# A change to a kernel

A Trainium2 kernel in raw Bass. Each change is traced through the code before it is run; then its result is given, and at the end why.

## The inputs

From the reference program:

~~~python
kernel_name = 'mk_decoder_postln_d1_seqx_r8_951b7f'
~~~

The reference program's inputs, by name, type and shape:

~~~text
x: float32 [32, 64, 256]
ctx_512: float32 [32, 64, 64]
L0_attn_Wq: float32 [256, 256]
L0_attn_Wk: float32 [256, 256]
L0_attn_Wv: float32 [256, 256]
L0_attn_Wg: float32 [256, 256]
L0_attn_Wp: float32 [256, 256]
L0_xattn_Wq: float32 [2048, 256]
L0_xattn_w_kc_q: float32 [16, 128, 192]
L0_xattn_w_kc_kv: float32 [16, 128, 64]
L0_xattn_W_qr: float32 [16, 192, 64]
L0_xattn_W_kr: float32 [16, 64, 64]
L0_xattn_Wo: float32 [256, 2048]
L0_ffn_gate_weight: float32 [32, 256]
L0_ffn_gate_up_proj: float32 [32, 192, 256]
L0_ffn_down_proj: float32 [32, 256, 96]
L0_ffn_layer_alpha: float32 []
~~~

## The kernel

This version passes the check below. Parts that the changes do not touch are left out, as marked.

~~~python
from contextlib import ExitStack
import numpy as np
import concourse.bass as bass
from concourse import mybir
F32 = mybir.dt.float32
F32R = mybir.dt.float32r
I32 = mybir.dt.int32
ALU = mybir.AluOpType
ACT = mybir.ActivationFunctionType
AX = mybir.AxisListType.X
P = 128
D = 256
KC = D // P
SEQ = 64
TOKENS = 32 * SEQ
TILES = 4
BT = TILES * P
BLOCKS = TOKENS // BT
SEQS = BT // SEQ
PAIRS = 8
# ... lines 21 to 23 left out
EXPERTS = 32
# ... lines 25 to 28 left out
ROWS = GROUP * INTER // P
# ... lines 30 to 35 left out
def build(nc, a, out, c_dram):
    ctx = ExitStack()
    sb = lambda stack, name, shape, dt=F32: stack.enter_context(nc.sbuf_tensor(name, shape, dt))
    sem = lambda name: ctx.enter_context(nc.semaphore(name))
    x2T_all = sb(ctx, "x2T_all", [P, KC, TOKENS])
    c_all = sb(ctx, "c_all", [P, BLOCKS * TILES, EXPERTS])
    ident = sb(ctx, "ident", [P, P])
    att = ExitStack()
    w_hi = sb(att, "w_hi", [P, 4, KC, D], F32R)
    w_lo = sb(att, "w_lo", [P, 4, KC, D], F32R)
# ... lines 46 to 48 left out
    ropeq = sb(att, "ropeq", [P, 6, SEQ])
    ropek = sb(att, "ropek", [P, 2, DC])
    mask = sb(att, "mask", [P, P])
    wp = sb(att, "wp", [P, KC, D])
    xb = sb(att, "xb", [P, TILES, D])
    xn = sb(att, "xn", [P, TILES, D])
# ... lines 55 to 59 left out
    u_w = sb(att, "u_w", [P, PAIRS, D])
# ... lines 61 to 66 left out
    x1 = sb(att, "x1", [P, TILES, D])
# ... lines 68 to 72 left out
    stats = sb(att, "stats", [P, TILES, 6])
    rt = sb(att, "rt", [P, 4, TILES, EXPERTS])
    top = sb(att, "top", [P, TILES, TOPK])
    rs = sb(att, "rs", [P, 8, TILES])
# ... lines 77 to 79 left out
    mx = small[:, 24:56].rearrange("p (k h) -> p k h", h=16)
    sm = small[:, 56:88].rearrange("p (k h) -> p k h", h=16)
    neg = small[:, 88:89]
    qT, kT, gT = qkgv[:, 0:2], qkgv[:, 2:4], qkgv[:, 4:6]
    v = qkgv[:, 6:8].rearrange("p a (t d) -> p (a t) d", d=D)
# ... lines 85 to 95 left out
    raw_w = [prod[:, i, :].rearrange("p (c n) -> p c n", n=D) for i in range(2, 6)]
    att.close()
    ffn = ExitStack()
    f_raw = sb(ffn, "f_raw", [P, 2, KC * 2 * GW + ROWS * D])
    f_hi = sb(ffn, "f_hi", [P, 2, KC * 2 * GW + ROWS * D], F32R)
    f_lo = sb(ffn, "f_lo", [P, 2, KC * 2 * GW + ROWS * D], F32R)
    cT = sb(ffn, "cT", [P, TOKENS])
    cb = sb(ffn, "cb", [P, 2, TOKENS])
    y_hi = sb(ffn, "y_hi", [P, KC, TOKENS], F32R)
    y_lo = sb(ffn, "y_lo", [P, KC, TOKENS], F32R)
    sg = sb(ffn, "sg", [P, 2, BT])
    su = sb(ffn, "su", [P, 2, BT])
    hc = sb(ffn, "hc", [P, 2, BT])
    h_hi = sb(ffn, "h_hi", [P, 3, BT], F32R)
    h_lo = sb(ffn, "h_lo", [P, 3, BT], F32R)
# ... lines 111 to 116 stand in the diff
    acc = x2T_all
    GU = KC * 2 * GW
    def gate_up(w, kc, gu, j):
        o = (kc * 2 + gu) * GW + j * P
        return w[:, o:o + P]
    def down(w, j, m):
        o = GU + j * D + m * P
        return w[:, o:o + P]
    ps = ctx.enter_context(nc.psum_tensor("ps", [P, 8, 512], F32))
    bank = lambda i: ps[:, i, :]
    LOGITS = ps[:, 7, KC * P:KC * P + TILES * EXPERTS]
    LAST_LOGITS = ps[:, 4, 0:TILES * EXPERTS]
# ... lines 129 to 151 left out
    s_q, s_rp, s_rope = sem("q_big_in_psum"), sem("rope_products_ready"), sem("roped_ready")
    s_qr, s_lq = sem("latent_q_in_psum"), sem("latent_q_ready")
    s_sc, s_sub, s_exp, s_nrm = sem("xscores_in_psum"), sem("shifted_ready"), sem("exp_ready"), sem("weights_ready")
# ... lines 155 to 163 left out
    s_fload = [sem("even_expert_weights_loaded"), sem("odd_expert_weights_loaded")]
    s_fhi, s_flo = sem("expert_weights_hi"), sem("expert_weights_lo")
    s_ctp, s_cT, s_cdram = sem("cT_in_psum"), sem("cT_ready"), sem("cT_stored")
    s_cb = [[sem(f"routing_rows_{w}_{n}_loaded") for n in range(BLOCKS)] for w in range(2)]
    s_yhi, s_ylo = sem("y_hi_ready"), sem("y_lo_ready")
    s_g, s_up = sem("gate_in_psum"), sem("up_in_psum")
# ... lines 170 to 176 stand in the diff
        def step(self, ins):
            ins.then_inc(self.s, 1)
            self.n += 1
            return self.n
        def need(self, n=None):
            self.eng.wait_ge(self.s, self.n if n is None else n)
        def restart(self):
            self.need()
            self.eng.sem_clear(self.s)
            self.n = 0
    def split_matmuls(pe, dst, l_hi, l_lo, r_hi, r_lo, first, last, check=False):
        pe.matmul(dst, l_hi, r_hi, start=first, stop=False, skip_group_check=check)
        pe.matmul(dst, l_hi, r_lo, start=False, stop=False, skip_group_check=check)
        return pe.matmul(dst, l_lo, r_hi, start=False, stop=last, skip_group_check=check)
    def rsqrt(dve, own, value, y, t):
        own.need()
        own.step(dve.tensor_scalar(y.bitcast(I32), value.bitcast(I32), -0.5, RSQRT_SEED, ALU.mult, ALU.add))
        for _ in range(4):
            own.need()
            own.step(dve.tensor_tensor(t, y, y, ALU.mult))
            own.need()
            own.step(dve.scalar_tensor_tensor(out=t, in0=t, scalar=-0.5, in1=value, op0=ALU.mult, op1=ALU.mult))
            own.need()
            own.step(dve.scalar_tensor_tensor(out=y, in0=t, scalar=1.5, in1=y, op0=ALU.add, op1=ALU.mult))
    STEPS = 2 * BLOCKS * ROWS
    NB = 2 * BLOCKS
    def place(k):
        return k // (BLOCKS * ROWS) % 2, k // ROWS % BLOCKS, k % ROWS
    cols = lambda n: slice(n * BT, (n + 1) * BT)
    def over_groups(eng, body):
        body(0, True, False)
        with eng.Fori(0, GROUPS // 2 - 2) as i:
            body(i + 1, False, False)
        body(GROUPS // 2 - 1, False, True)
    C_BANKS = (6, 7, 5, 4)
    def turn_c(pe, n):
        if n == LAST:
            pe.wait_ge(s_c, BLOCKS)
        else:
            pe.wait_ge(s_kept, 32 * LAST + 1)
        for t in range(TILES):
            src = rt[:, 3, t, :] if n == LAST else c_all[:, TILES * n + t, :]
            mm = pe.transpose(ps[0:EXPERTS, C_BANKS[n], t * P:(t + 1) * P], src, ident[:])
        mm.then_inc(s_ctp, 1)
    def cT_out(act, n):
        act.wait_ge(s_q, 24 * BLOCKS)
        act.wait_ge(s_ctp, n + 1)
        act.activation(cT[0:EXPERTS, cols(n)], ps[0:EXPERTS, C_BANKS[n], :], ACT.Copy).then_inc(s_cT, 1)
    def y_hi_out(act, n):
        src = x2T[:] if n == LAST else x2T_all[:, :, cols(n)]
        if n == LAST:
            act.wait_ge(s_x2T, 4 * BLOCKS)
        else:
            act.wait_ge(s_q, 24 * BLOCKS)
            act.wait_ge(s_kept, 32 * LAST + 1)
        act.activation(y_hi[:, :, cols(n)], src, ACT.Copy).then_inc(s_yhi, 1)
    def y_lo_out(pool, n):
        src = x2T[:] if n == LAST else x2T_all[:, :, cols(n)]
        pool.wait_ge(s_yhi, n + 1)
        pool.tensor_tensor(y_lo[:, :, cols(n)], src, y_hi[:, :, cols(n)].bitcast(F32), ALU.subtract).then_inc(s_ylo, 1)
    def f_hi_out(act, w, part):
        s = slice(part * 768, (part + 1) * 768)
        act.activation(f_hi[:, w, s], f_raw[:, w, s], ACT.Copy).then_inc(s_fhi, 1)
# ... lines 240 to 247 stand in the diff
            def hi(k):
                act.wait_ge(s_hc, base + k + 1)
                if not first or k >= 3:
                    act.wait_ge(s_d, base + k - 2)
                act.activation(h_hi[:, k % 3], hc[:, k % 2], ACT.Copy).then_inc(s_hhi, 1)
            for k in range(STEPS):
                act.wait_ge(s_g, base + k + 1)
                if not first or k >= 2:
                    act.wait_ge(s_su, base + k - 1)
                act.activation(sg[:, k % 2], bank(2 * (k % 2)), ACT.Silu).then_inc(s_sg, 1)
                if not first or k >= 1:
                    hi(k - 1)
                if first and k == X2_STEP:
                    x2T_out(LAST, 2, 7)
                    x2T_out(LAST, 3, 5)
                if first and k == LOGITS_STEP:
                    act.wait_ge(s_lsub, BLOCKS)
                    act.activation(rt[:, 1], rt[:, 0], ACT.Exp).then_inc(s_lexp, 1)
                if first and k == 3:
                    y_hi_out(act, LAST)
                if first and k == TURN_C:
                    cT_out(act, LAST)
                if 4 <= k < 7:
                    if k == 4:
                        act.wait_ge(s_fload[1], it * 32 + 32)
                    f_hi_out(act, 1, k - 4)
                if 14 <= k < 17 and not last:
                    if k == 14:
# ... lines 276 to 283 stand in the diff
        def body(it, first, last):
# ... lines 285 to 290 stand in the diff
            sp.dma_start(f_raw[:, w, 0:GU], a["L0_ffn_gate_up_proj"][g]).then_inc(s_fload[w], 16)
            sp.dma_start(f_raw[:, w, GU:], a["L0_ffn_down_proj"][g]).then_inc(s_fload[w], 16)
        def load_c(w, g, n):
            rows = c_dram[g, :, cols(n)].unsqueeze(1).broadcast_to((GROUP, SHARE, BT))
            sp.dma_start(cb[:, w, cols(n)], rows).then_inc(s_cb[w][n], 16)
        def store_c(n):
# ... lines 297 to 301 left out
        sp.wait_ge(s_qr, PAIRS * BLOCKS)
        sp.wait_ge(s_q, 24 * BLOCKS)
        sp.wait_ge(s_kept, 32 * LAST + 1)
        load(0, 0)
        load(1, 1)
        for n in range(LAST):
            store_c(n)
        keep_x2(LAST)
        store_c(LAST)
        with sp.Fori(0, GROUPS // 2 - 1) as it:
            for w in range(2):
                sp.wait_ge(s_flo, 2 * it + w + 1)
                load(w, 2 * it + w + 2)
            for w in range(2):
                for n in range(BLOCKS):
                    sp.wait_ge(s_hc, it * STEPS + w * (STEPS // 2) + ROWS * (n + 1))
                    load_c(w, 2 * it + w + 2, n)
        for n in range(BLOCKS):
# ... lines 320 to 327 stand in the diff
            f = FINAL_BANKS[n]
            y = ps[:, f:f + 2, :].rearrange("p k (t d) -> p (k t) d", d=D)
            own.need()
            if part == 0:
# ... lines 332 to 356 stand in the diff
                    dve.wait_ge(s_kept, 32 * LAST + 17)
                dve.wait_ge(s_d, base + ROWS * (nb + 1))
                dve.wait_ge(s_acc, it * NB + nb + 1)
                dve.tensor_tensor(acc[:, :, cols(n)], acc[:, :, cols(n)], ps[:, 6:8, :], ALU.add).then_inc(s_acc, 1)
            for k in range(STEPS):
                if (k - 5) % ROWS == 0 and (not first or k >= 5):
                    accumulate((k - 5) // ROWS)
                w, n, j = place(k)
                dve.wait_ge(s_sg, base + k + 1)
                dve.wait_ge(s_up, base + k + 1)
                dve.tensor_tensor(su[:, k % 2], sg[:, k % 2], bank(2 * (k % 2) + 1), ALU.mult).then_inc(s_su, 1)
                if j == 0:
# ... lines 369 to 390 stand in the diff
            base = it * STEPS
            def up(k):
                w, n, j = place(k)
                f = 2 * (k % 2)
                if k % (STEPS // 2) == 0:
                    pe.wait_ge(s_fhi, 3 * (2 * it + w) + 3)
                    pe.wait_ge(s_flo, 2 * it + w + 1)
# ... lines 398 to 404 stand in the diff
                    pe.wait_ge(s_su, base + k - 1)
                for gu, s in ((0, s_g), (1, s_up)):
                    for kc in range(KC):
                        mm = split_matmuls(pe, bank(f + gu), gate_up(f_hi[:, w], kc, gu, j), gate_up(f_lo[:, w], kc, gu, j),
                                           y_hi[:, kc, cols(n)], y_lo[:, kc, cols(n)], kc == 0, kc == KC - 1)
                    mm.then_inc(s, 1)
            def dn(k):
                w, n, j = place(k)
                pe.wait_ge(s_hlo, base + k + 1)
                if first and k == 0:
                    pe.wait_ge(s_r2, 4 * BLOCKS)
                    pe.wait_ge(s_x2T, 4 * BLOCKS)
                if j == 0:
                    pe.wait_ge(s_acc, it * NB + k // ROWS + 1)
                for m in range(KC):
                    mm = split_matmuls(pe, bank(6 + m), down(f_hi[:, w], j, m), down(f_lo[:, w], j, m),
                                       h_hi[:, k % 3], h_lo[:, k % 3], j == 0, j == ROWS - 1)
                mm.then_inc(s_d, 1)
            def turn_out(n):
                pe.wait_ge(s_acc, GROUPS * BLOCKS - BLOCKS + n + 2)
                if n == 1:
                    pe.wait_ge(s_res, TILES)
                if n >= 2:
                    pe.wait_ge(s_su, GROUPS * BLOCKS * ROWS + n - LAST)
                f = FINAL_BANKS[n]
                for t in range(TILES):
                    for m in range(KC):
                        c = n * BT + t * P
                        mm = pe.transpose(ps[:, f + t // 2, (t % 2) * D + m * P:(t % 2) * D + (m + 1) * P],
                                          acc[:, m, c:c + P], ident[:])
                mm.then_inc(s_ft, 1)
            for k in range(STEPS):
                up(k)
                if not first or k >= 2:
                    dn(k - 2)
                if first and k == X2_STEP:
                    pe.wait_ge(s_x2T, 4 * BLOCKS - 2)
                    turn_x2(LAST, 2, 7)
                    pe.wait_ge(s_ct, 8 * BLOCKS)
                    turn_x2(LAST, 3, 5)
                if first and k == LOGITS_STEP:
                    logits(LAST, LAST_LOGITS)
                if first and k == TURN_C:
                    turn_c(pe, LAST)
                if last and k == FINAL_STEP:
                    turn_out(0)
                if last and k == FINAL_STEP + 3:
                    turn_out(1)
            if last:
                dn(STEPS - 2)
                turn_out(2)
                dn(STEPS - 1)
# ... lines 457 to 459 left out
    LAST = BLOCKS - 1
    def over_blocks(eng, linear, pairs, cross):
        linear(0)
        pairs(0, False, True)
        with eng.Fori(0, LAST - 1) as b:
            cross(b, True)
            pairs(b + 1, True, True)
        cross(LAST - 1, True)
        pairs(LAST, True, False)
        cross(LAST, False)
    @block.sync
    def _(sp):
# ... lines 472 to 504 left out
        def keep_c(b):
            sp.wait_ge(s_c, b + 1)
            sp.dma_start(c_all[:, bass.ts(b, TILES), :], rt[:, 3, :, :]).then_inc(s_kept, 16)
# ... lines 508 to 524 left out
    def _(pool):
# ... lines 526 to 530 left out
        def rope_kv(b):
            pool.wait_ge(s_kv, 32 * b + 32)
            for lo, src in ((0, 32), (32, 0)):
                sink = ropek[:, 1, lo:lo + 32].unsqueeze(1).broadcast_to((P, SEQS, 32))
                pool.tensor_tensor(kt[:, :, lo:lo + 32], kv[:, :, src:src + 32], sink, ALU.mult).then_inc(s_kprod, 1)
            pool.wait_ge(s_kprod, 3 * b + 2)
            pool.tensor_tensor(kv[:], kv[:], cosk, ALU.mult).then_inc(s_kprod, 1)
        def diagonal(b):
            pool.wait_ge(s_kprod, 3 * b + 3)
            for h in range(2):
# ... lines 541 to 543 left out
                pool.tensor_tensor(bd[r, :, 64 * h:64 * h + 64], kv[r], kt[r], ALU.add).then_inc(s_bd, 1)
# ... lines 545 to 548 left out
        def pairs(b, later, following):
            if later:
                pool.wait_ge(s_uo, 4 * b)
            for p in range(PAIRS):
                for k in range(3):
                    pool.wait_ge(s_rp, 24 * b + 3 * p + k + 1)
                    if p >= 2 and k == 0:
                        pool.wait_ge(s_qr, 8 * b + p - 1)
                    pool.tensor_tensor(roped[:, p % 2, k], prod[:, 2 * k], prod[:, 2 * k + 1], ALU.add)\
                        .then_inc(s_rope, 1)
        def cross(b, following):
# ... lines 560 to 563 left out
            else:
                for n in range(LAST):
# ... lines 566 to 571 left out
    def _(act):
        def squares(b):
            act.wait_ge(s_xb, 16 * b + 16)
            for t in range(TILES):
                act.activation(xn[:, t], xb[:, t], ACT.Square, accum_out=ss[:, t:t + 1]).then_inc(s_ss, 1)
        def xT_hi_out(b, m, s_in, s_done):
            act.wait_ge(s_in, 2 * b + m + 1)
            act.activation(xT_hi[:, m], bank((6, 7)[m]), ACT.Copy).then_inc(s_done, 1)
        def tanh(b, i):
            act.wait_ge(s_pj, 8 * b + i + 1)
            act.activation(qkgv[:, (0, 1, 2, 3, 6, 7, 4, 5)[i]], bank(6 + i % 2), ACT.Tanh, scale=0.5).then_inc(s_th, 1)
        def x2T_out(b, t, f):
# ... lines 584 to 586 left out
            act.activation(x2T[:, :, t * P:(t + 1) * P],
                           ps[:, f, 0:KC * P].rearrange("p (c s) -> p c s", c=KC), ACT.Copy).then_inc(s_x2T, 1)
        def bdT_out(b, i):
            act.wait_ge(s_bdt, 2 * b + i + 1)
            act.activation(bdT[:, 4 * i:4 * i + 4, :].rearrange("p s n -> p (s n)"), bank(6 + i), ACT.Copy)\
                .then_inc(s_bdT, 1)
        def a_hi_out(k):
            p, kc = k // KC, k % KC
            act.wait_ge(s_aps, k + 1)
            act.activation(a_hi[:, kc, p, :], ps[:, k % 4, 0:384], ACT.Copy).then_inc(s_ahi, 1)
        def linear(b):
# ... lines 598 to 605 left out
            for p in range(PAIRS):
                act.wait_ge(s_mps, p + 1)
                act.activation(m_w[:, p, :], ps[:, 4 + p % 2, 0:384], ACT.Copy).then_inc(s_m, 1)
# ... lines 609 to 612 left out
            for p in range(PAIRS):
                act.wait_ge(s_ups, p + 1)
                act.activation(u_w[:, p, :], ps[:, 4 + p % 2, 0:D], ACT.Copy).then_inc(s_u, 1)
# ... lines 616 to 621 left out
        def pairs(b, later, following):
# ... lines 623 to 627 left out
            for p in range(PAIRS):
                act.wait_ge(s_qr, 8 * b + p + 1)
                act.activation(lq[:, p], bank(6 + p % 2), ACT.Copy).then_inc(s_lq, 1)
                if later and p == 0:
                    x2T_out(b - 1, 3, 7)
                    act.activation(x1[:], xn[:], ACT.Copy).then_inc(s_x1c, 1)
                    act.wait_ge(s_lsub, b)
                    act.activation(rt[:, 1], rt[:, 0], ACT.Exp).then_inc(s_lexp, 1)
                if following and p == 1:
                    act.wait_ge(s_x1c, b + 1)
                    squares(b + 1)
# ... lines 639 to 646 stand in the diff
                    .then_inc(s_at, 1)
            def context(t):
                for h in range(2):
                    act.wait_ge(s_av, 8 * b + 2 * t + h + 1)
                    act.activation(ct[:, :, 64 * h:64 * h + 64], bank(4 + h).rearrange("p (r s) -> p r s", s=SEQ),
                                   ACT.Copy).then_inc(s_ct, 1)
            xout = lambda t: x2T_out(b, t, 5 if following else 7)
            if following:
# ... lines 655 to 674 left out
                xout(0)
                turned(3)
                xout(1)
                context(3)
                xT_hi_out(n, 0, s_x1t, s_x1hi)
                xT_hi_out(n, 1, s_x1t, s_x1hi)
# ... lines 681 to 690 stand in the diff
                expo(2)
                turned(1)
                context(1)
                act.wait_ge(s_fload[0], 32)
                f_hi_out(act, 0, 0)
                expo(3)
# ... lines 697 to 709 left out
    def _(dve):
        own = Own(dve, s_own_v)
        bc = lambda x, n: x.unsqueeze(2).broadcast_to((P, x.shape[1], n))
        def norm_rows(src, t0, n, s_done):
            for t in range(t0, t0 + n):
                own.step(dve.bn_stats(stats[:, t, :], src[:, t]))
            own.need()
            for t in range(t0, t0 + n):
                own.step(dve.bn_aggr(mv[:, t, :], stats[:, t, :]))
            own.need()
            val, y, w = (nt[:, k, t0:t0 + n] for k in range(3))
            own.step(dve.tensor_scalar(val, mv[:, t0:t0 + n, 1], LN_EPS, None, ALU.add))
            rsqrt(dve, own, val, y, w)
            own.need()
            for t in range(t0, t0 + n):
                dve.tensor_scalar(src[:, t], src[:, t], mv[:, t, 0:1], nt[:, 1, t:t + 1], ALU.subtract, ALU.mult)\
                    .then_inc(s_done, 1)
        def rms(b):
            dve.wait_ge(s_ss, 4 * b + 4)
            own.need()
            own.step(dve.tensor_scalar(nt[:, 0], ss, 1.0 / D, RMS_EPS, ALU.mult, ALU.add))
            rsqrt(dve, own, nt[:, 0], nt[:, 1], nt[:, 2])
            own.need()
            for t in range(TILES):
                dve.tensor_scalar(xn[:, t], xb[:, t], nt[:, 1, t:t + 1], None, ALU.mult).then_inc(s_xn, 1)
        def xT_lo_out(b, m, s_in, s_done):
            dve.wait_ge(s_in, 2 * b + m + 1)
            dve.tensor_tensor(xT_lo[:, m], bank(6 + m), xT_hi[:, m].bitcast(F32), ALU.subtract).then_inc(s_done, 1)
        def silu(b, i):
            dve.wait_ge(s_th, 8 * b + i + 1)
            dst = qkgv[:, (0, 1, 2, 3, 6, 7)[i]]
            dve.scalar_tensor_tensor(out=dst, in0=dst, scalar=1.0, in1=bank(6 + i % 2), op0=ALU.add, op1=ALU.mult)\
                .then_inc(s_pa, 1)
        def masked(b):
            dve.wait_ge(s_st, b + 1)
            dve.tensor_tensor(st[:].rearrange("p (t n) -> p t n", n=P), bank(6).rearrange("p (t n) -> p t n", n=P),
                              mask[:].unsqueeze(1).broadcast_to((P, TILES, P)), ALU.mult).then_inc(s_sm, 1)
        def gated(b, m):
            dve.wait_ge(s_ot, 2 * b + m + 1)
            dve.scalar_tensor_tensor(out=gT[:, m], in0=gT[:, m], scalar=1.0, in1=bank((7, 6)[m]),
                                     op0=ALU.add, op1=ALU.mult).then_inc(s_og, 1)
        def residual1(b, i):
            dve.wait_ge(s_y, 2 * b + i + 1)
            dve.scalar_tensor_tensor(
                out=xn[:, 2 * i:2 * i + 2], in0=bank(7 - i).rearrange("p (t n) -> p t n", n=D), scalar=1.0 / 16,
                in1=xb[:, 2 * i:2 * i + 2], op0=ALU.mult, op1=ALU.add).then_inc(s_r1, 1)
        def norm1(b):
            dve.wait_ge(s_r1, 2 * b + 2)
            own.need()
            norm_rows(xn, 0, TILES, s_x1)
        def a_lo_out(k):
            p, kc = k // KC, k % KC
            dve.wait_ge(s_ahi, k + 1)
            dve.tensor_tensor(a_lo[:, kc, p, :], ps[:, k % 4, 0:384], a_hi[:, kc, p, :].bitcast(F32), ALU.subtract)\
                .then_inc(s_alo, 1)
        def linear(b):
            rms(b)
            dve.wait_ge(s_raw0, 64)
            for i in range(4):
                dve.wait_ge(s_whi, i + 1)
                dve.tensor_tensor(w_lo[:, i], raw_w[i], w_hi[:, i].bitcast(F32), ALU.subtract).then_inc(s_wlo, 1)
# ... lines 771 to 792 left out
            own.step(dve.tensor_scalar(neg, alpha[:], 0.0, None, ALU.is_lt))
            own.restart()
        t64 = lambda ap: ap.rearrange("p (s n) -> p s n", n=SEQ)
        def times(dst, src, table, r=slice(0, P), o=slice(0, P)):
            return dve.tensor_tensor(
                t64(prod[o, dst, :]), t64(ps[r, src, :]),
                ropeq[r, table, :].unsqueeze(1).broadcast_to((r.stop - r.start, SEQS, SEQ)), ALU.mult)
        def pairs(b, later, following):
            own.need()
            for p in range(PAIRS):
# ... lines 803 to 805 left out
                for k in range(3):
                    if p >= 1:
                        dve.wait_ge(s_rope, 24 * b + 3 * p - 2 + k)
                    if k < 2:
                        dve.wait_ge(s_q, 24 * b + 3 * p + 2)
                        times(2 * k, f + k, 2 * k)
                        times(2 * k + 1, f + 1 - k, 2 * k + 1).then_inc(s_rp, 1)
                    else:
# ... lines 814 to 816 left out
                        times(5, f + 2, 5, slice(0, 64), slice(64, 128)).then_inc(s_rp, 1)
                if later and p == 0:
                    norm2(b - 1, 3)
                if later and p == 1:
                    shift_logits(b - 1, LOGITS)
                if later and 2 <= p < 5:
                    route(b - 1, p - 2)
# ... lines 824 to 847 stand in the diff
                dve.wait_ge(s_x1c, b + 1)
            dve.tensor_tensor(x1[:, t], ps[:, f, 0:D], x1[:, t], ALU.add).then_inc(s_r2, 1)
        def norm2(b, t):
            dve.wait_ge(s_r2, 4 * b + t + 1)
            own.need()
            norm_rows(x1, t, 1, s_x2)
        r0, r1, r2, r3 = (rt[:, k] for k in range(4))
        row = lambda k: rs[:, k, :]
        rb = lambda k: bc(row(k), EXPERTS)
        def tt(o, x, y, op):
            own.need()
            own.step(dve.tensor_tensor(o, x, y, op))
        def red(o, x, op):
            own.need()
            own.step(dve.tensor_reduce(o, x, AX, op))
        def shift_logits(b, place):
# ... lines 864 to 866 left out
            own.need()
            dve.tensor_tensor(r0, lg, rb(0), ALU.subtract).then_inc(s_lsub, 1)
        def route(b, part):
            if part == 0:
                dve.wait_ge(s_lexp, b + 1)
                red(row(1), r1, ALU.add)
                own.need()
                own.step(dve.reciprocal(row(2), row(1)))
                tt(r0, r1, rb(2), ALU.mult)
                own.need()
                for t in range(TILES):
                    own.step(dve.max(top[:, t, :], r0[:, t]))
                own.need()
                for t in range(TILES):
                    own.step(dve.match_replace(r1[:, t], top[:, t, :], r0[:, t], -1.0))
                own.need()
                own.step(dve.scalar_tensor_tensor(out=r2, in0=r1, scalar=0.0, in1=r0, op0=ALU.is_lt, op1=ALU.mult))
            elif part == 1:
                red(row(0), r2, ALU.add)
                own.step(dve.tensor_tensor(row(3), top[:, :, 7], neg.broadcast_to((P, TILES)), ALU.mult))
                own.step(dve.tensor_scalar(rs[:, 4, 0:1], neg, -1.0, 1.0, ALU.mult, ALU.add))
                own.need()
                own.step(dve.tensor_scalar(row(1), row(0), 1e-12, None, ALU.max))
                own.step(dve.scalar_tensor_tensor(out=row(3), in0=top[:, :, 0], scalar=rs[:, 4, 0:1], in1=row(3),
                                                  op0=ALU.mult, op1=ALU.add))
                own.need()
                own.step(dve.reciprocal(row(2), row(1)))
                own.step(dve.tensor_tensor(r1, r0, rb(3), ALU.is_equal))
                own.need()
                own.step(dve.tensor_tensor(r2, r2, rb(2), ALU.mult))
                own.step(dve.tensor_tensor(r1, r1, rev_index[:].unsqueeze(1).broadcast_to((P, TILES, EXPERTS)),
                                           ALU.mult))
                red(row(5), r1, ALU.max)
                own.step(dve.tensor_scalar(r0, r2, alpha[:, 0:1], None, ALU.mult))
                tt(r1, r1, rb(5), ALU.is_equal)
                tt(r1, r1, r2, ALU.mult)
            else:
                red(row(6), r0, ALU.max)
                own.need()
                own.step(dve.tensor_scalar(row(7), row(6), TAU, None, ALU.is_lt))
                own.step(dve.scalar_tensor_tensor(out=r2, in0=r0, scalar=TAU, in1=r2, op0=ALU.is_ge, op1=ALU.mult))
                tt(r1, r1, rb(7), ALU.mult)
                tt(r2, r2, r1, ALU.add)
                red(row(0), r2, ALU.add)
                own.need()
                own.step(dve.tensor_scalar(row(1), row(0), 1e-12, None, ALU.max))
                own.need()
                own.step(dve.reciprocal(row(2), row(1)))
                own.need()
                dve.wait_ge(s_kept, 32 * b + 1)
                dve.tensor_tensor(r3, r2, rb(2), ALU.mult).then_inc(s_c, 1)
        def cross(b, following):
            n = b + 1
            if following:
# ... lines 921 to 931 left out
                silu(n, 4)
                residual2(b, 0, 4)
                normalise(b, 2)
                silu(n, 5)
                norm2(b, 0)
                shift(b, 3)
# ... lines 938 to 949 stand in the diff
                residual2(b, 3, 4)
                norm2(b, 2)
            else:
                shift(b, 0)
                shift(b, 1)
                normalise(b, 0)
                normalise(b, 1)
                shift(b, 2)
                residual2(b, 0, 6)
                normalise(b, 2)
                norm2(b, 0)
                shift(b, 3)
                residual2(b, 1, 6)
                normalise(b, 3)
                norm2(b, 1)
                residual2(b, 2, 6)
                norm2(b, 2)
                residual2(b, 3, 6)
                norm2(b, 3)
        over_blocks(dve, linear, pairs, cross)
        ffn_vector(dve, own, shift_logits, route)
    @block.tensor
    def _(pe):
        def turn_x(b, m, s_in, s_done):
            for t in range(TILES):
                pe.wait_ge(s_in, 4 * b + t + 1)
                mm = pe.transpose(ps[:, 6 + m, t * P:(t + 1) * P], xn[:, t, m * P:(m + 1) * P], ident[:])
            mm.then_inc(s_done, 1)
        def projection(b, i):
# ... lines 979 to 983 left out
            if w == 2:
                for t in (2 * m, 2 * m + 1):
                    s = slice(t * P, (t + 1) * P)
                    for kc in range(KC):
                        mm = split_matmuls(pe, ps[:, 6 + m, (t % 2) * D:(t % 2 + 1) * D], xT_hi[:, kc, s],
                                           xT_lo[:, kc, s], w_hi[:, w, kc, :], w_lo[:, w, kc, :],
                                           kc == 0, kc == KC - 1)
            else:
                s = slice(m * P, (m + 1) * P)
                for kc in range(KC):
                    mm = split_matmuls(pe, bank(6 + m), w_hi[:, w, kc, s], w_lo[:, w, kc, s], xT_hi[:, kc, :],
                                       xT_lo[:, kc, :], kc == 0, kc == KC - 1)
            mm.then_inc(s_pj, 1)
        def self_scores(b):
            pe.wait_ge(s_th, 8 * b + 7)
            for t in range(TILES):
                s = slice(t * P, (t + 1) * P)
                for kc in range(KC):
                    mm = pe.matmul(ps[:, 6, s], kT[:, kc, s], qT[:, kc, s], start=kc == 0, stop=kc == KC - 1)
            mm.then_inc(s_st, 1)
        def self_context(b, m):
# ... lines 1005 to 1008 left out
            for t in range(TILES):
                s = slice(t * P, (t + 1) * P)
                mm = pe.matmul(ps[:, 7 - m, s], v[:, t, m * P:(m + 1) * P], st[:, s], start=True, stop=True)
            mm.then_inc(s_ot, 1)
        def attn_out(b, i):
            pe.wait_ge(s_og, 2 * b + 2)
            for t in (2 * i, 2 * i + 1):
                for kc in range(KC):
                    mm = pe.matmul(ps[:, 7 - i, (t % 2) * D:(t % 2 + 1) * D], gT[:, kc, t * P:(t + 1) * P],
                                   wp[:, kc, :], start=kc == 0, stop=kc == KC - 1)
            mm.then_inc(s_y, 1)
        def turn_kv(b, i):
            pe.wait_ge(s_bd, 2 * b + 2)
            pe.wait_ge(s_x1lo, 2 * b + i + 1)
            for q in range(4 * i, 4 * i + 4):
                mm = pe.transpose(ps[:, 6 + i, (q % 4) * P:(q % 4 + 1) * P], bd[:, q, :], ident[:])
            mm.then_inc(s_bdt, 1)
        def fold_m():
            pe.wait_ge(s_raw2, 8 * 16)
            for p in range(PAIRS):
                if p >= 2:
                    pe.wait_ge(s_m, p - 1)
                for t in range(3):
                    mm = pe.matmul(ps[:, 4 + p % 2, t * P:(t + 1) * P], l_qr[:, p, t, :], r_kr[:, p, :],
                                   start=True, stop=True)
                mm.then_inc(s_mps, 1)
# ... lines 1035 to 1049 left out
        def fold_u():
            pe.wait_ge(s_raw3, 32)
            pe.wait_ge(s_m, PAIRS)
            for p in range(PAIRS):
                if p >= 2:
                    pe.wait_ge(s_u, p - 1)
                for h in range(2):
                    mm = pe.matmul(ps[64 * h:64 * h + 64, 4 + p % 2, 0:D], raw_kv[:, 2 * p + h, :],
                                   raw_wo[:, 2 * p + h, :], start=True, stop=True)
                mm.then_inc(s_ups, 1)
        def turn_x2(b, t, f):
            pe.wait_ge(s_x2, 4 * b + t + 1)
            for m in range(KC):
                mm = pe.transpose(ps[:, f, m * P:(m + 1) * P], x1[:, t, m * P:(m + 1) * P], ident[:])
            mm.then_inc(s_x2t, 1)
        def logits(b, place):
            pe.wait_ge(s_x2T, 4 * b + 4)
            for t in range(TILES):
                for kc in range(KC):
                    mm = pe.matmul(place[:, t * EXPERTS:(t + 1) * EXPERTS], x2T[:, kc, t * P:(t + 1) * P],
                                   gate_w[:, kc, :], start=kc == 0, stop=kc == KC - 1)
            mm.then_inc(s_lg, 1)
# ... lines 1072 to 1100 left out
        def pairs(b, later, following):
            def latent_q(p):
# ... lines 1103 to 1108 left out
                if p >= 2:
                    pe.wait_ge(s_lq, 8 * b + p - 1)
                for k in range(3):
                    pe.wait_ge(s_rope, 24 * b + 3 * p + k + 1)
                    mm = pe.matmul(bank(6 + p % 2), m_w[:, p, k * P:(k + 1) * P], roped[:, p % 2, k, :],
                                   start=k == 0, stop=k == 2)
                mm.then_inc(s_qr, 1)
            pe.wait_ge(s_x1lo, 2 * b + 2)
            for p in range(PAIRS):
# ... lines 1118 to 1122 left out
                if p >= 2:
                    pe.wait_ge(s_rp, 24 * b + 3 * p - 3)
                for k in range(3):
                    s = slice(k * P, (k + 1) * P)
                    for kc in range(KC):
                        mm = split_matmuls(pe, bank(3 * (p % 2) + k), a_hi[:, kc, p, s], a_lo[:, kc, p, s],
                                           xT_hi[:, kc, :], xT_lo[:, kc, :], kc == 0, kc == KC - 1)
                    mm.then_inc(s_q, 1)
                if later and p == 2:
                    logits(b - 1, LOGITS)
                if p >= 1:
                    latent_q(p - 1)
                if later and p == 1:
                    turn_x2(b - 1, 3, 7)
            latent_q(PAIRS - 1)
        def cross(b, following):
# ... lines 1139 to 1157 stand in the diff
            def context(t):
                pe.wait_ge(s_at, 4 * b + t + 1)
                if following and t >= 1:
                    pe.wait_ge(s_r2, 4 * b + t)
                if not following and t == 0:
                    pe.wait_ge(s_cT, LAST)
                for h in range(2):
# ... lines 1165 to 1168 left out
                    pe.matmul(bank(4 + h), bd[:, 2 * t + h, :], at[:, t % 2, :, 64 * h:64 * h + 64],
                              start=True, stop=True).then_inc(s_av, 1)
            def project(t):
                f = 4 if following else 6
                pe.wait_ge(s_ct, 8 * b + 2 * t + 2)
                if not following and t >= 1:
                    pe.wait_ge(s_r2, 4 * b + t)
                for p in range(PAIRS):
                    mm = pe.matmul(ps[:, f, 0:D], ct[:, p, :], u_w[:, p, :], start=p == 0, stop=p == PAIRS - 1)
                mm.then_inc(s_uo, 1)
# ... lines 1179 to 1184 left out
            if following:
                pe.wait_ge(s_lq, 8 * b + 7)
                turn_x(n, 0, s_xn, s_xt)
                pe.wait_ge(s_lq, 8 * b + 8)
# ... lines 1189 to 1200 left out
                project(0)
# ... lines 1202 to 1206 left out
                turn(2)
                project(1)
                self_scores(n)
                context(2)
                xout(0)
                self_context(n, 0)
# ... lines 1213 to 1221 stand in the diff
                turn_x(n, 0, s_x1, s_x1t)
                turn_x(n, 1, s_x1, s_x1t)
# ... lines 1224 to 1234 stand in the diff
                turn(1)
                project(0)
                context(1)
                scores(3)
                turn(2)
                project(1)
# ... lines 1241 to 1243 left out
                project(2)
                context(3)
                xout(1)
                project(3)
# ... lines 1248 to 1250 left out
def _constants():
# ... lines 1252 to 1254 left out
    c["mask"] = ((j // SEQ == i // SEQ) & (j <= i)).astype(f)
    def table(dim):
        inv = (f(1.0) / np.power(f(10000.0), np.arange(0, dim, 2, dtype=f) / f(dim))).astype(f)
        ang = np.repeat(np.arange(SEQ, dtype=f)[:, None] * inv[None, :], 2, axis=1)
# ... lines 1259 to 1271 left out
def kernel(**inputs):
# ... lines 1273 to 1276 left out
    lay = {
        "x": x["x"].reshape(BLOCKS, TILES, P, D).transpose(0, 2, 1, 3),
        "ctx_512": x["ctx_512"].reshape(BLOCKS, SEQS, SEQ, DC).transpose(0, 2, 1, 3),
# ... lines 1280 to 1288 left out
        "L0_ffn_down_proj": x["L0_ffn_down_proj"].transpose(0, 2, 1).reshape(GROUPS, GROUP, ROWS, SHARE, D)
                            .transpose(0, 1, 3, 2, 4).reshape(GROUPS, P, ROWS * D),
# ... lines 1291 to 1297 left out
    out = nc.dram_tensor("out", (BLOCKS, P, TILES, D), F32, kind="ExternalOutput").ap()
# ... lines 1299 to 1301 left out
    return np.ascontiguousarray(got.transpose(0, 2, 1, 3)).reshape(32, SEQ, D)
~~~

## The check

Each version is built for the chip and then run in the instruction-level simulator with its race detector on. The run must end, and the outputs must be finite and agree with the reference within bounds. A version can fail by a data race, a semaphore race, a deadlock, NaN or inf, wrong values, a read of memory that it has not written, or a refusal by the build. The simulator fills memory that was never written with NaN and refuses most reads of bytes that still belong to an earlier tile.

## Change 1, to the kernel above

~~~diff
--- before.py
+++ after.py
@@ -111,6 +111,7 @@
     res = sb(ffn, "res", [P, BLOCKS, TILES, D])
     fst = sb(ffn, "fst", [P, TILES, 6])
     fsm = sb(ffn, "fsm", [P, 24])
+    fscale = sb(ffn, "fscale", [P, BLOCKS, 2, TILES])
     fmv = fsm[:, 0:8].rearrange("p (t c) -> p t c", c=2)
     fnt = fsm[:, 8:20].rearrange("p (k t) -> p k t", t=4)
     ffn.close()
@@ -170,7 +171,7 @@
     s_sg, s_su, s_hc = sem("silu_ready"), sem("silu_up_ready"), sem("hidden_ready")
     s_hhi, s_hlo = sem("hidden_hi_ready"), sem("hidden_lo_ready")
     s_d, s_acc = sem("down_step_done"), sem("accumulated")
-    s_ft, s_res, s_out = sem("ffn_out_in_psum"), sem("result_ready"), sem("result_stored")
+    s_ft, s_scale, s_res, s_out = sem("ffn_out_in_psum"), sem("final_scale_ready"), sem("result_ready"), sem("result_stored")
     class Own:
         def __init__(self, eng, s):
             self.eng, self.s, self.n = eng, s, 0
@@ -240,8 +241,18 @@
     def f_lo_out(pool, w, g):
         pool.wait_ge(s_fhi, g * 3 + 3)
         pool.tensor_tensor(f_lo[:, w], f_raw[:, w], f_hi[:, w].bitcast(F32), ALU.subtract).then_inc(s_flo, 1)
+    def h_lo_out(eng, done, k, used=True):
+        eng.wait_ge(s_hhi, done + 1)
+        if used:
+            eng.wait_ge(s_d, done - 2)
+        if eng is nc.gpsimd and k == POOL_STEP:
+            eng.wait_ge(s_hlo, done)
+        eng.tensor_tensor(h_lo[:, k % 3], hc[:, k % 2], h_hi[:, k % 3].bitcast(F32), ALU.subtract).then_inc(s_hlo, 1)
     TURN_C = 7
-    X2_STEP, LOGITS_STEP, ROUTE_STEP = 0, 1, 2
+    X2_STEP, LOGITS_STEP, ROUTE_STEPS = 0, 1, (2, 4, 5)
+    FINAL_BANKS = (4, 4, 0, 2)
+    POOL_STEP = 17
+    FINAL_STEP = 19
     def ffn_scalar(act, x2T_out):
         def body(it, first, last):
             base = it * STEPS
@@ -276,8 +287,20 @@
                         act.wait_ge(s_fload[0], it * 32 + 64)
                         act.wait_ge(s_d, base + STEPS // 2)
                     f_hi_out(act, 0, k - 14)
+                if last and k == FINAL_STEP + 3:
+                    final_apply(0)
             if last:
                 hi(STEPS - 1)
+                final_apply(1)
+                final_apply(2)
+                final_apply(3)
+        def final_apply(n):
+            f = FINAL_BANKS[n]
+            y = ps[:, f:f + 2, :].rearrange("p k (t d) -> p (k t) d", d=D)
+            act.wait_ge(s_scale, n + 1)
+            for t in range(TILES):
+                act.activation(res[:, n, t], y[:, t], ACT.Identity, bias=fscale[:, n, 1, t:t + 1],
+                               scale=fscale[:, n, 0, t:t + 1]).then_inc(s_res, 1)
         over_groups(act, body)
     def ffn_pool(pool):
         y_lo_out(pool, LAST)
@@ -285,6 +308,9 @@
             f_lo_out(pool, 1, 2 * it + 1)
             if not last:
                 f_lo_out(pool, 0, 2 * it + 2)
+            else:
+                for k in range(POOL_STEP, STEPS):
+                    h_lo_out(pool, it * STEPS + k, k)
         over_groups(pool, body)
     def ffn_sync(sp, keep_x2):
         def load(w, g):
@@ -320,8 +346,6 @@
             sp.wait_ge(s_res, TILES * (n + 1))
             sp.dma_start(out[n], res[:, n]).then_inc(s_out, 16)
         sp.wait_ge(s_out, 16 * BLOCKS)
-    FINAL_BANKS = (4, 4, 0, 2)
-    FINAL_STEP = 19
     def ffn_vector(dve, own, shift_logits, route):
         dve.sem_inc(s_acc, 1)
         def final_norm(n, part):
@@ -332,25 +356,20 @@
                 dve.wait_ge(s_ft, n + 1)
                 for t in range(TILES):
                     own.step(dve.bn_stats(fst[:, t, :], y[:, t]))
-            elif part == 1:
+            else:
                 for t in range(TILES):
                     own.step(dve.bn_aggr(fmv[:, t, :], fst[:, t, :]))
                 own.need()
                 own.step(dve.tensor_scalar(fnt[:, 0], fmv[:, :, 1], LN_EPS, None, ALU.add))
-                rsqrt(dve, own, fnt[:, 0], fnt[:, 1], fnt[:, 2])
-            else:
-                for t in range(TILES):
-                    dve.tensor_scalar(res[:, n, t], y[:, t], fmv[:, t, 0:1], fnt[:, 1, t:t + 1], ALU.subtract, ALU.mult)\
-                        .then_inc(s_res, 1)
-                dve.wait_ge(s_res, TILES * (n + 1))
+                rsqrt(dve, own, fnt[:, 0], fscale[:, n, 0], fnt[:, 2])
+                own.need()
+                dve.scalar_tensor_tensor(out=fscale[:, n, 1], in0=fmv[:, :, 0], scalar=-1.0, in1=fscale[:, n, 0],
+                                         op0=ALU.mult, op1=ALU.mult).then_inc(s_scale, 1)
+                dve.wait_ge(s_scale, n + 1)
         def body(it, first, last):
             base = it * STEPS
             def lo(k):
-                dve.wait_ge(s_hhi, base + k + 1)
-                if not first or k >= 3:
-                    dve.wait_ge(s_d, base + k - 2)
-                dve.tensor_tensor(h_lo[:, k % 3], hc[:, k % 2], h_hi[:, k % 3].bitcast(F32), ALU.subtract)\
-                    .then_inc(s_hlo, 1)
+                h_lo_out(dve, base + k, k, not first or k >= 3)
             def accumulate(nb):
                 n = nb % BLOCKS
                 if first and nb == LAST:
@@ -369,22 +388,23 @@
                     dve.wait_ge(s_cb[w][n], it * 16 + 16)
                 dve.wait_ge(s_su, base + k + 1)
                 dve.tensor_tensor(hc[:, k % 2], su[:, k % 2], cb[:, w, cols(n)], ALU.mult).then_inc(s_hc, 1)
-                if not first or k >= 1:
+                if (not first or k >= 1) and not (last and k > POOL_STEP):
                     lo(k - 1)
                 if first and k == LOGITS_STEP:
                     shift_logits(LAST, LAST_LOGITS)
-                if first and 0 <= k - ROUTE_STEP < 3:
-                    route(LAST, k - ROUTE_STEP)
-                if last and FINAL_STEP < k:
-                    final_norm((k - FINAL_STEP - 1) // 3, (k - FINAL_STEP - 1) % 3)
+                if first and k in ROUTE_STEPS:
+                    route(LAST, ROUTE_STEPS.index(k))
+                if last and k in (FINAL_STEP + 1, FINAL_STEP + 2):
+                    final_norm(0, k - FINAL_STEP - 1)
+                if last and k == FINAL_STEP + 4:
+                    final_norm(1, 0)
             if last:
-                lo(STEPS - 1)
+                final_norm(1, 1)
+                final_norm(2, 0)
+                final_norm(2, 1)
                 accumulate(NB - 1)
-                final_norm(1, 1)
-                final_norm(1, 2)
-                for n in (2, 3):
-                    for part in range(3):
-                        final_norm(n, part)
+                final_norm(3, 0)
+                final_norm(3, 1)
         over_groups(dve, body)
     def ffn_tensor(pe, turn_x2, logits):
         def body(it, first, last):
@@ -398,7 +418,7 @@
                 if first and j == 0 and k < BLOCKS * ROWS:
                     pe.wait_ge(s_ylo, n + 1)
                 if first and k == 0:
-                    pe.wait_ge(s_sub, 4 * BLOCKS)
+                    pe.wait_ge(s_sub, 8 * BLOCKS)
                 if first and k == 1:
                     pe.wait_ge(s_at, 4 * BLOCKS)
                 if not first or k >= 2:
@@ -639,8 +659,10 @@
         def cross(b, following):
             n = b + 1
             def expo(t):
-                act.wait_ge(s_sub, 4 * b + t + 1)
-                act.activation(e[:, t % 2], e[:, t % 2], ACT.Exp).then_inc(s_exp, 1)
+                for i in range(2):
+                    w = e[:, t % 2, i * 512:(i + 1) * 512]
+                    act.wait_ge(s_sub, 8 * b + 2 * t + i + 1)
+                    act.activation(w, w, ACT.Exp).then_inc(s_exp, 1)
             def turned(t):
                 act.wait_ge(s_tp, 4 * b + t + 1)
                 act.activation(at[:, t % 2], ps[:, 2:4, :].rearrange("p k (r s) -> p (k r) s", s=P), ACT.Copy)\
@@ -681,10 +703,10 @@
                 bdT_out(n, 0)
                 bdT_out(n, 1)
             else:
+                for m in range(LAST):
+                    cT_out(act, m)
                 expo(0)
                 expo(1)
-                for m in range(LAST):
-                    cT_out(act, m)
                 turned(0)
                 context(0)
                 y_hi_out(act, 0)
@@ -824,24 +846,29 @@
             own.restart()
         heads = lambda ap: ap.rearrange("p (h l) -> p h l", l=SEQ)
         def shift(b, t):
-            dve.wait_ge(s_sc, 4 * b + t + 1)
             if t == 0:
                 dve.wait_ge(s_rope, 24 * b + 24)
             if t >= 2:
                 dve.wait_ge(s_tp, 4 * b + t - 1)
-            sc = ps[:, 0:2, :].rearrange("p k (h l) -> p (k h) l", l=SEQ)
-            own.need()
-            own.step(dve.tensor_reduce(mx[:, t % 2], sc, AX, ALU.max))
-            own.need()
-            dve.tensor_tensor(heads(e[:, t % 2]), sc, bc(mx[:, t % 2], SEQ), ALU.subtract).then_inc(s_sub, 1)
+            for i in range(2):
+                dve.wait_ge(s_sc, 8 * b + 2 * t + i + 1)
+                sc = heads(bank(i))
+                m = mx[:, t % 2, 8 * i:8 * i + 8]
+                own.need()
+                own.step(dve.tensor_reduce(m, sc, AX, ALU.max))
+                own.need()
+                dve.tensor_tensor(heads(e[:, t % 2, i * 512:(i + 1) * 512]), sc, bc(m, SEQ), ALU.subtract)\
+                    .then_inc(s_sub, 1)
         def normalise(b, t):
-            dve.wait_ge(s_exp, 4 * b + t + 1)
-            own.need()
-            own.step(dve.tensor_reduce(sm[:, 0], heads(e[:, t % 2]), AX, ALU.add))
-            own.need()
-            own.step(dve.reciprocal(sm[:, 1], sm[:, 0]))
-            own.need()
-            dve.tensor_tensor(heads(e[:, t % 2]), heads(e[:, t % 2]), bc(sm[:, 1], SEQ), ALU.mult).then_inc(s_nrm, 1)
+            for i in range(2):
+                dve.wait_ge(s_exp, 8 * b + 2 * t + i + 1)
+                w = heads(e[:, t % 2, i * 512:(i + 1) * 512])
+                own.need()
+                own.step(dve.tensor_reduce(sm[:, 0, 8 * i:8 * i + 8], w, AX, ALU.add))
+                own.need()
+                own.step(dve.reciprocal(sm[:, 1, 8 * i:8 * i + 8], sm[:, 0, 8 * i:8 * i + 8]))
+                own.need()
+                dve.tensor_tensor(w, w, bc(sm[:, 1, 8 * i:8 * i + 8], SEQ), ALU.mult).then_inc(s_nrm, 1)
         def residual2(b, t, f):
             dve.wait_ge(s_uo, 4 * b + t + 1)
             if t == 0:
@@ -938,12 +965,12 @@
                 residual2(b, 1, 4)
                 normalise(b, 3)
                 masked(n)
-                norm2(b, 1)
                 gated(n, 0)
                 gated(n, 1)
+                norm2(b, 1)
                 residual1(n, 0)
+                residual2(b, 2, 4)
                 residual1(n, 1)
-                residual2(b, 2, 4)
                 norm1(n)
                 xT_lo_out(n, 0, s_x1hi, s_x1lo)
                 xT_lo_out(n, 1, s_x1hi, s_x1lo)
@@ -1139,19 +1166,21 @@
             n = b + 1
             def scores(t):
                 pe.wait_ge(s_rp, 24 * b + 24)
-                if t >= 1:
-                    pe.wait_ge(s_sub, 4 * b + t)
                 for p in range(PAIRS):
+                    if t >= 1 and p % 4 == 0:
+                        pe.wait_ge(s_sub, 8 * b + 2 * t - 1 + p // 4)
                     if t == 0:
                         pe.wait_ge(s_lq, 8 * b + p + 1)
                     for h in range(2):
                         mm = pe.matmul(ps[64 * h:64 * h + 64, p // 4, (p % 4) * P:(p % 4 + 1) * P],
                                        lq[:, p, t * P + 64 * h:t * P + 64 * h + 64], bdT[:, 2 * t + h, :],
                                        start=True, stop=True)
-                mm.then_inc(s_sc, 1)
+                    if p % 4 == 3:
+                        mm.then_inc(s_sc, 1)
             def turn(t):
-                pe.wait_ge(s_nrm, 4 * b + t + 1)
                 for p in range(PAIRS):
+                    if p % 4 == 0:
+                        pe.wait_ge(s_nrm, 8 * b + 2 * t + p // 4 + 1)
                     mm = pe.transpose(ps[:, 2 + p // 4, (p % 4) * P:(p % 4 + 1) * P], e[:, t % 2, p * P:(p + 1) * P],
                                       ident[:])
                 mm.then_inc(s_tp, 1)
@@ -1213,9 +1242,9 @@
                 self_context(n, 1)
                 turn(3)
                 attn_out(n, 0)
+                project(2)
                 attn_out(n, 1)
                 xout(1)
-                project(2)
                 context(3)
                 pe.drain().then_inc(s_seqfree, 1)
                 project(3)
@@ -1224,11 +1253,14 @@
                 turn_kv(n, 0)
                 turn_kv(n, 1)
             else:
+                pe.wait_ge(s_lq, 8 * b + 7)
+                turn_c(pe, 0)
+                pe.wait_ge(s_lq, 8 * b + 8)
+                turn_c(pe, 1)
+                pe.wait_ge(s_rp, 24 * b + 24)
+                turn_c(pe, 2)
                 scores(0)
-                turn_c(pe, 0)
-                turn_c(pe, 1)
                 scores(1)
-                turn_c(pe, 2)
                 turn(0)
                 context(0)
                 scores(2)
~~~

### Trace

1. Diff, in order.
 - `fscale` [P,4,2,4] is added in `ffn` (128 bytes per partition), with semaphore `s_scale`.
 - `h_lo_out` is factored out. `ROUTE_STEPS`, `POOL_STEP=17` and `FINAL_STEP=19` are constants.
 - ACT gains `final_apply` (banks 4, 4, 0, 2, writes `res`, increments `s_res`).
 - Pool runs `h_lo_out` for k=17 and up in the last body.
 - DVE `final_norm` is cut to two parts, drops lo for k>17 in the last body, and reorders the tail.
 - PE's first wait on `s_sub` becomes `8 * BLOCKS`.
 - `expo`, `shift`, `normalise`, `scores` and `turn` work in halves (banks 0/1, `e`, `mx`, `sm`, counts doubled).
 - DVE moves `norm2(b, 1)` and `residual2(b, 2, 4)`; PE moves `project(2)` before `attn_out(n, 1)`.
 - In the last cross, `turn_c` and `cT_out` go first.

2. Sizes. `f_hi_out` copies three parts of 768, so the row is 2304 = 4·GW + ROWS·256. `X2_STEP` and the step arithmetic fit GW=384, ROWS=3. Then STEPS=24, and FINAL_STEP+4=23 is the last step. The names `FINAL_BANKS` and `FINAL_STEP`, used by `ffn_scalar`, are now defined above it.

3. `fscale`. DVE writes plane 0 in `rsqrt` and plane 1 in the `scalar_tensor_tensor`, whose increment is `s_scale`; an `own.need()` lies between. ACT waits `s_scale >= n+1` before reading either. The value is scale·y + (−mean·scale), which equals (y−mean)·scale. All is fp32, and bias and scale are [P,1] operands, which the Trainium skill's page "ScalarE: Activation LUTs" allows. The next block's `fmv` is written only after `dve.wait_ge(s_scale, n + 1)`. Correct.

4. Can the tail deadlock? PE at k=22 does up(22), dn(20), then turn_out(1), waiting `s_res >= 4`. ACT at k=22 does Silu, hi(21), final_apply(0), which needs `s_scale >= 1` from DVE k=21. DVE k=21 needs only up(21). At k=23 DVE's `final_norm(1, 0)` needs turn_out(1), placed before up(23). turn_out(2) needs the accumulate of nb=6, at DVE k=23 before the norm, with `s_d` at base+21, meaning dn(20). The last accumulate stands before `final_norm(3, 0)`. There is no cycle in the printed lines.

5. Halved scores. Counts per block become 8 for `s_sc`, `s_sub`, `s_exp`, `s_nrm`. For t=1, scores waits `s_sub` 8b+1 before bank 0 and 8b+2 before bank 1: those are shift(0) i=0 and i=1. For t=3 it waits 8b+5 and 8b+6, again the previous tile's halves. shift(2) waits `s_tp` 4b+1 before rewriting `e[:, 0]`. turn(t) waits 8b+2t+1 for p=0 and 8b+2t+2 for p=4. At the FFN start, 8·BLOCKS=32 is the full count. These match.

6. `turn_c` moved. Bank 6 last held latent_q(6), read by lq 7: `s_lq` 8b+7. Bank 7 gets 8b+8. Bank 5 held the last query slice, read by times: `s_rp` 24b+24. context(0) waits `s_cT >= LAST` before banks 4/5. cT_out keeps its `s_q` wait. The aliased att bytes under `cT` depend on omitted declarations, so no claim is made there.

7. Following cross. PE: attn_out(0), project(2), attn_out(1). DVE: residual1(n,0), residual2(b,2), residual1(n,1). The orders agree, and project(2) writes bank 4 after `s_ct` says that context(2) was copied out. norm2(b,1) now comes after gated; its consumer xout(1) comes after both attn_out calls. It closes.

8. The split of h_lo. DVE at step k runs lo(k-1) unless k>17, so it covers lo(16) at most. Pool covers 17 to 23. Pool's first waits `s_hlo >= base+17`, so the increments of the two engines are ordered and dn(k)'s `s_hlo >= base+k+1` keeps its meaning. The h_lo slot of k: `s_d >= base+k-2` is dn(k-3), the last user. Inputs are SBUF only, as Pool requires.

9. What else did DVE's lo carry? It waited `s_hhi` and stood on DVE before the rewrite of `hc[:, k % 2]`. Does anything now hold the rewrite of `hc` behind Pool's read? Take k=19: DVE writes `hc[:, 1]`, which Pool reads in lo(17) as `hc[:, k % 2]`. DVE's waits before the write:
 - `s_sg >= base+20`: ACT's Silu(19) follows hi(17). This covers ACT's own read of `hc[:, 1]`, since ACT is a FIFO, but ACT never waits on Pool's lo(17).
 - `s_up >= base+20`: PE order is up(18), dn(16), up(19), dn(17). dn(16) waits `s_hlo >= base+17`, which is DVE's lo(16). The wait for lo(17) is in dn(17), after up(19).
 - `s_su >= base+20`: DVE's own.
 - `s_cb` only at j==0; k=19 has j=1. That is a load from SP.
 No `s_hlo` wait exists on DVE.

10. Could another chain carry it? ACT's hi(17) precedes Silu(19), and waits `s_hc` and `s_d >= base+15`: dn(14). up(19) waits `s_su >= base+18`. accumulate at k=17 waits `s_d` base+15, and at k=20 base+18, meaning dn(17), which comes after hc(19). So none covers lo(17) before hc(19). Next trip, k=20: `s_up` base+21 follows dn(17), giving lo(17), but the slot's reader is lo(18). k=21 reaches lo(18), and needs lo(19). k=23: accumulate(6) waits base+21, dn(20), and needs lo(21). Each trip is short by one step.

11. In time, Pool's 512-column subtract is likely over well before a whole PE step passes, so values may come out right. But the order rests on timing only: Pool's read starts from `s_hhi >= base+18`, and may stall for as long as `f_lo_out` on the same queue lasts. The detector looks for accesses that nothing orders, and this pair, Pool read against DVE write, is one.

12. Weighing. Halved softmax, final scaling, turn_c and the tail order close on their waits. The open item is `hc` in the last body, k=19 to 23, where the removed same-engine order was not replaced by a wait. Values and progress look sound, so the expected first report is an unordered write-after-read on `hc` between DVE and Pool.

Verdict before the run: it fails with a data race (chance of passing: 13 in 100).

### Result

The version failed with a data race.

~~~text
RaceCondition: Single-core race (core 0)
WRITE(hc) without proper synchronization with prior op READ(hc) which is Pool instruction #136, but this WRITE is only synchronized with Pool instructions through #135.
Prior Instruction I-623 :  PL TensorTensor wait:S[hidden_lo_ready]>=89 out=[dt.float32r@h_lo_set+1024:[[1536, 128], [1, 512]]] in=[dt.float32@hc_set+512:[[1024, 128], [1, 512]], dt.float32@h_hi_set+1024:[[1536, 128], [1, 512]]] op=AluOpType.subtract  update:S[hidden_lo_ready]++1
Current Instruction I-4100 : DVE TensorTensor wait:S[silu_up_ready]>=92 out=[dt.float32@hc_set+512:[[1024, 128], [1, 512]]] in=[dt.float32@su_set+512:[[1024, 128], [1, 512]], dt.float32@cb_set+3072:[[4096, 128], [1, 512]]] op=AluOpType.mult  update:S[hidden_ready]++1
~~~

## Trying a fix

Step 9 already found this fault. The write I-4100, waiting `silu_up_ready` >= 92, is DVE's `hc[:, 1]` at k=19 with base 72. The read I-623, waiting `hidden_lo_ready` >= 89, is Pool's k=17; a wait for its increment, 90, is missing.

~~~diff
--- before.py
+++ after.py
@@ -388,4 +388,6 @@
                     dve.wait_ge(s_cb[w][n], it * 16 + 16)
                 dve.wait_ge(s_su, base + k + 1)
+                if last and k >= POOL_STEP + 2:
+                    dve.wait_ge(s_hlo, base + k - 1)
                 dve.tensor_tensor(hc[:, k % 2], su[:, k % 2], cb[:, w, cols(n)], ALU.mult).then_inc(s_hc, 1)
                 if (not first or k >= 1) and not (last and k > POOL_STEP):
~~~

Pool's subtract for k-2 raises `s_hlo` to base+k-1, so all five rewrites, k=19 to 23, now follow their reader. That subtract needs hi(k-2), which ACT runs in step k-1, and dn(k-5); neither needs hc(k), so no cycle arises. At k=23 hi(21) stands before `final_apply(0)`. Uncounted increments come later on Pool. What remains is a second fault hidden by the first, such as one resting on left-out lines. Chance of passing: 88 in 100.

The patched version passed the check.

The run confirms that the five added waits order each rewrite of `hc` after Pool's read, and no second fault showed; the patched version was not run on a chip. The patch cures the fault. From k=19 DVE's queue stands before each rewrite of `hc` until Pool's subtract for k-2 is done; the rewrite has to follow that read in any case. A wait for `s_hlo` >= base+k-1 in PE's `up(k)` could carry the order through `s_up`; that is untested.

## Why change 1 failed

The rule that decides the case is in the message: a write must be ordered after another engine's read of the same bytes. The Trainium skill's architecture page calls unsynchronised access to the same memory by parallel engines a real hazard, so a chip could corrupt `h_lo`, depending on timing. Before the change, `lo(k - 1)` stood on DVE ahead of `su(k + 1)`, and DVE waits for that one's `s_su` before the slot's next rewrite, `hc(k + 1)`.

The trace in hindsight. The forecast was right. Steps 9 and 10 decided it, and the patched version's pass bears them out.

Step 11 is false in "may stall for as long as `f_lo_out` on the same queue lasts". `up(12)` waits `s_flo` ≥ 2·3+1+1 = 8, which is the last `f_lo_out`, so that work has ended before k=17. Step 11's "likely over well before a whole PE step passes" was a guess: `up(19)` waits for `s_su` ≥ 90, `su(17)`, and need not wait for `hi(17)`.

Step 4's "DVE k=21 needs only up(21)" is too narrow: DVE at k=21 also waits for `s_sg` ≥ base+22, which is Silu(21) on ACT. That Silu stands before `final_apply(0)` in ACT's queue. Since j is 0 at k=21, DVE waits there for `s_cb` too, but SP issues that load once `s_hc` reaches 72, which is `hc(23)` of the previous body. So no cycle follows.

Step 2's GW=384 and ROWS=3 were inferred, since the lines that fix their values are left out; the message's counts agree with STEPS=24. Step 6 leaned on left-out bank lines and left the aliased bytes open. The patched version's pass settles its doubts for the simulator only.

To carry over. When a reader of a double-buffered slot moves to another engine, list what the old engine's queue order and waits protected, and check with numbers that the rewriting engine waits, directly or through a chain of waits, for the increment of that reader or of a later compute instruction or drain on the reader's engine. A wait on a chain that reaches only the previous step's read is one short.
